# A change to a kernel

A Trainium2 kernel in raw Bass. Each change is traced through the code before it is run; then its result is given, and at the end why.

## The inputs

The reference program's inputs, by name, type and shape:

~~~text
x: float32 [8, 256, 256]
cond_1024: float32 [8, 256]
ctx_1024: float32 [8, 77, 256]
mask_BxS2_bf1: bool [8, 77]
mask_SxS_bk0: bool [256, 256]
L0_xcond_adaLN_W: float32 [256, 2304]
L0_xcond_adaLN_b: float32 [2304]
L0_xcond_norm1_w: float32 [256]
L0_xcond_qkv_W: float32 [256, 768]
L0_xcond_attn_out_W: float32 [256, 256]
L0_xcond_normc_w: float32 [256]
L0_xcond_cq_W: float32 [256, 256]
L0_xcond_ck_W: float32 [256, 256]
L0_xcond_cv_W: float32 [256, 256]
L0_xcond_co_W: float32 [256, 256]
L0_xcond_norm2_w: float32 [256]
L0_xcond_mlp_W1: float32 [256, 1024]
L0_xcond_mlp_b1: float32 [1024]
L0_xcond_mlp_W2: float32 [1024, 256]
L0_xcond_mlp_b2: float32 [256]
L1_xcond_w_ada: float32 [256, 2304]
L1_xcond_b_ada: float32 [2304]
L1_xcond_w_qkv: float32 [256, 768]
L1_xcond_b_qkv: float32 [768]
L1_xcond_w_so: float32 [256, 256]
L1_xcond_b_so: float32 [256]
L1_xcond_w_q: float32 [256, 256]
L1_xcond_b_q: float32 [256]
L1_xcond_w_kv: float32 [256, 512]
L1_xcond_b_kv: float32 [512]
L1_xcond_w_co: float32 [256, 256]
L1_xcond_b_co: float32 [256]
L1_xcond_w_m1: float32 [256, 2048]
L1_xcond_b_m1: float32 [2048]
L1_xcond_w_m2: float32 [1024, 256]
L1_xcond_b_m2: float32 [256]
L2_xcond_W_mod: float32 [256, 1536]
L2_xcond_b_mod: float32 [1536]
L2_xcond_W_qkv: float32 [256, 768]
L2_xcond_b_qkv: float32 [768]
L2_xcond_W_proj: float32 [256, 256]
L2_xcond_b_proj: float32 [256]
L2_xcond_W_qc: float32 [256, 256]
L2_xcond_b_qc: float32 [256]
L2_xcond_W_kvc: float32 [256, 512]
L2_xcond_b_kvc: float32 [512]
L2_xcond_W_cproj: float32 [256, 256]
L2_xcond_b_cproj: float32 [256]
L2_xcond_W_mlp1: float32 [256, 1024]
L2_xcond_b_mlp1: float32 [1024]
L2_xcond_W_mlp2: float32 [1024, 256]
L2_xcond_b_mlp2: float32 [256]
L3_xcond_ln_gamma: float32 [256]
L3_xcond_ln_beta: float32 [256]
L3_xcond_Wq: float32 [256, 256]
L3_xcond_Wk: float32 [256, 256]
L3_xcond_Wv: float32 [256, 256]
L3_xcond_router_W: float32 [768, 3]
L3_xcond_router_b: float32 [3]
L3_xcond_e_w1: float32 [3, 768, 512]
L3_xcond_e_b1: float32 [3, 512]
L3_xcond_e_w2: float32 [3, 512, 256]
L3_xcond_e_b2: float32 [3, 256]
L3_xcond_gate_w1: float32 [768, 256]
L3_xcond_gate_b1: float32 [256]
L3_xcond_gate_w2: float32 [256, 256]
L3_xcond_gate_b2: float32 [256]
L3_xcond_out_w: float32 [256, 256]
L3_xcond_out_b: float32 [256]
~~~

## The kernel

This version passes the check below. Parts that the changes do not touch are left out, as marked.

~~~python
from contextlib import ExitStack
import concourse.bass as bass
from concourse import mybir
ALU = mybir.AluOpType
ACT = mybir.ActivationFunctionType
F32 = mybir.dt.float32
U8 = mybir.dt.uint8
I32 = mybir.dt.int32
AX_X = mybir.AxisListType.X
P = 128
B, S, D = 8, 256, 256
SC = 77
SCP = 96
H, HD = 16, 16
CT = D // P
QT = S // P
HPT = P // HD
PAIR = 2
# ... lines 19 to 21 left out
E_N, RH = 3, 512
# ... lines 23 to 25 left out
SCALE = HD ** -0.5
# ... lines 27 to 30 left out
SELF = {0: (2, 2), 1: (4, 1), 2: (2, 2)}
# ... lines 32 to 34 left out
class Mark:
    def __init__(self, sem, per):
        self.sem, self.per, self.credit = sem, per, max(per)
    def base(self, l):
        return self.credit + TURNS * sum(self.per[:l])
    def of(self, l, i, k):
        return i * self.per[l] + (self.base(l) + k)
# ... lines 42 to 48 stand in the diff
    return [a, 2 * a, 2 * a + c, 2 * a + 2 * c]
def between(l):
# ... lines 51 to 59 stand in the diff
    m = [f"M{x}" for x in range(HT_N if l == 1 else HT_N // 2)]
    first = [(x, 0) for x in m]
    if l == 1:
        first[5:5] = [("T2", 1)]
    else:
        first[4:4] = [("T2", 1)]
    first[1:1] = [("OC", 1)]
    return first + [("MO", 0)] + [(x, 1) for x in m] + [("MO", 1)]
def projection_uses(l):
    both = lambda *names: [(n, j, o) for j in range(PAIR) for n, o in names]
    if l < 3:
        uses = both(("T0", "A"))
        uses += both(("K", "A" if l == 0 else "V"), ("Q", "A"), ("V0", "V"))
        owner = {"VC": "A", "O": "V", "T1": "A", "QC": "A", "OC": "V", "T2": "A", "MO": "V"}
        rest = [x for step in sorted(between(l)) for x in between(l)[step]] + tail(l)
        uses += [(n, j, owner.get(n, "V" if l == 1 else "A")) for n, j in rest]
    else:
        uses = both(("T0", "A"), ("VC", "A"))
        uses += both(("Q", "A")) + both(("S", "A")) + both(("PT", "A"))
        uses += both(("EV", "A")) + both(("RL", "A")) + both(("RT", "V"))
        uses += both(*[(f"M{m}", "A") for m in range(M3 // 2)])
        uses += both(*[(f"E{e}", "V") for e in range(E_N)])
        uses += both(("GO", "V")) + both(("RR", "A")) + both(("OUT", "V"))
    return uses
NSELF = [PAIR * groups(SELF[l][0]) for l in range(3)]
NCROSS = PAIR * groups(CROSS[0])
NG = [n + NCROSS for n in NSELF] + [0]
USES = [projection_uses(l) for l in range(4)]
INDEX = [{(n, j): k for k, (n, j, _) in enumerate(u)} for u in USES]
# ... lines 89 to 94 stand in the diff
           ("L1_xcond_b_qkv", 6), ("L1_xcond_b_q", 2), ("L1_xcond_b_kv", 4), ("L1_xcond_b_m1", 16),
           ("L2_xcond_b_qkv", 6), ("L2_xcond_b_qc", 2), ("L2_xcond_b_kvc", 4), ("L2_xcond_b_mlp1", 8),
           ("L3_xcond_ln_gamma", 2), ("L3_xcond_ln_beta", 2), ("L3_xcond_e_b1", 12), ("L3_xcond_gate_b1", 2)]
ROW, NROW = {}, 0
# ... lines 99 to 106 left out
KEY_BANKS = CT * ((B * SC + 511) // 512)
# ... lines 108 to 111 left out
def mod_rows(KM, l):
    n = (0, 9 * D, 18 * D, 24 * D)
    return KM[0:B].rearrange("p j c h s -> p (j c h s)")[:, n[l]:n[l + 1]]
def padded(VP, j, t, n):
    return VP[0:n, j, t].rearrange("p h e (u d) -> p h (e u) d", d=HD)[:, :, 0:4:3, :]
# ... lines 117 to 121 left out
def build(nc, a, out):
    A = lambda l, n: a[f"L{l}_xcond_{n}"]
    with ExitStack() as ctx:
        def sb(name, shape, dt=F32):
            return ctx.enter_context(nc.sbuf_tensor(name, shape, dt))
        def sem(name):
            return ctx.enter_context(nc.semaphore(name))
# ... lines 129 to 131 left out
        KM = sb("KM", [P, PAIR, CT, HPT, S])
# ... lines 133 to 138 left out
        kT = sb("kT", [P, PAIR, CT, S])
# ... lines 140 to 144 left out
        kcT = sb("kcT", [P, CT, B * SC])
# ... lines 146 to 153 left out
        maskS = sb("maskS", [P, QT, S])
        maskC = sb("maskC", [P, B, SC])
        maskCj = sb("maskCj", [P, PAIR, SC])
        maskSw = sb("maskSw", [P, QT * S // 4], I32)
        maskCw = sb("maskCw", [P, B * SC // 4], I32)
# ... lines 159 to 167 left out
        left1 = maskS[:, :, :].rearrange("p t k -> p (t k)")[:, 0:4 * SC].rearrange("p (h k) -> p h k", h=4)
        left2 = maskC[:, :, :].rearrange("p (n h) k -> p n h k", n=2)
        rden = sb("rden", [P, CT * S])
        sums = sb("sums", [P, PAIR, QT, H])
        rsum = sb("rsum", [P, QT, H])
        stats = sb("stats", [P, PAIR, QT, 6])
# ... lines 174 to 179 stand in the diff
        ranchor = sb("ranchor", [E_N, B + 1])
        ranc = sb("ranc", [E_N, PAIR])
        rb = sb("rb", [E_N, 1])
# ... lines 183 to 186 left out
        scratch = nc.dram_tensor("gate_rows", [3, B, 3 * D], F32, kind="Internal").ap()
        bank = [ctx.enter_context(nc.psum_tensor(f"bank{n}", [P, 512], F32)) for n in range(8)]
        pj, ps, pt, po, pn = bank[0:2], bank[2:4], bank[4:6], bank[6], bank[7]
# ... lines 190 to 195 stand in the diff
        s_phase = sem("engine_done_with_layer")
        s_pre_full = sem("prelude_bank_full")
        s_pre_empty = sem("prelude_bank_emptied_by_scalar")
        s_rows = sem("modulation_rows_bank_emptied_by_vector")
        s_pre_dve = sem("prelude_vector_step")
        s_pre_act = sem("prelude_scalar_step")
# ... lines 202 to 213 stand in the diff
        var_ready = mark("variance_ready", [2 * n for n in NLN])
        rstd_ready = mark("rstd_ready", [2 * n for n in NLN])
        xh_ready = mark("tokens_normalised", [2 * n for n in NLN])
        rope_ready = mark("rope_done", [4, 0, 0, 0])
        scored = mark("scores_ready", NG)
        maxed = mark("max_ready", NG)
        exped = mark("exp_ready", NG)
        chosen = mark("topk_applied", [0, NCROSS, 0, 0])
        turned = mark("probs_transposed", NG)
        copied = [mark(f"probsT_copied_{n}", [sum(by_vector(l, g) == (n == "vector") for g in range(NG[l])) for l in range(4)]) for n in ("scalar", "vector")]
        sums_turned = mark("denominators_transposed", [4, 4, 4, 0])
        sums_copied = mark("denominators_copied", [4, 4, 4, 0])
        spread = mark("denominators_spread", [4, 4, 4, 0])
        summed = mark("values_summed", NG)
        normed = mark("heads_normalised", [4, 4, 4, 0])
# ... lines 229 to 235 stand in the diff
        dve_own = mark("vector_own_step", DVE_LINKS)
        def region(buf, at, *shape):
            n = 1
# ... lines 239 to 243 left out
            elif len(shape) == 3:
# ... lines 245 to 261 left out
        W3 = lay(w_even, [("out", CT, D), ("e1a", E_N, CT, RH), ("g1a", CT, D), ("r", 4, E_N), ("ra", CT, E_N)])
# ... lines 263 to 266 left out
        kp = lambda w: w.rearrange("(k p) n -> p k n", p=P)
        LOADS = [
            [("qkv", "qkv_W"), ("so", "attn_out_W"), ("cq", "cq_W"), ("ck", "ck_W"), ("cv", "cv_W"), ("co", "co_W"), ("m1", "mlp_W1"), ("m2", "mlp_W2")],
# ... lines 270 to 276 stand in the diff
        VC = lambda l, name: ROW[f"L{l}_xcond_{name}"]
        BK = {1: VC(1, "b_qkv") + 2, 2: VC(2, "b_qkv") + 2}
        BV = {(1, 0): VC(1, "b_qkv") + 4, (2, 0): VC(2, "b_qkv") + 4, (1, 1): VC(1, "b_kv") + 2, (2, 1): VC(2, "b_kvc") + 2}
        BKC = {1: VC(1, "b_kv"), 2: VC(2, "b_kvc")}
        B1 = {0: VC(0, "mlp_b1"), 1: VC(1, "b_m1"), 2: VC(2, "b_mlp1")}
        MOD = {0: [(0, 1, 2), (3, 4, 5), (6, 7, 8)], 1: [(0, 1, 2), (3, 4, 5), (6, 7, 8)], 2: [(0, 1, 2), None, (3, 4, 5)]}
        def wait_full(eng, l, i, name, j):
            eng.wait_ge(full.sem, full.of(l, i, INDEX[l][name, j] + 1))
        def wait_taken(eng, l, i, name, j):
            k = INDEX[l][name, j]
            m = emptied[USES[l][k][2]]
            eng.wait_ge(m.sem, m.of(l, i, ORDER[l][k]))
        def wait_free(eng, l, i, name, j, *needs):
# ... lines 290 to 292 left out
            least = {owner: ORDER[l][last] - (0 if k >= 2 else emptied[owner].per[l])}
# ... lines 294 to 297 left out
            for owner, k_ in least.items():
                eng.wait_ge(emptied[owner].sem, emptied[owner].of(l, i, k_))
# ... lines 300 to 302 left out
        def wait_group(eng, m, l, i, n, start=0):
            if n >= start:
                eng.wait_ge(m.sem, m.of(l, i, n - start + 1))
            else:
                eng.wait_ge(m.sem, m.before(l, i, m.per[l] + n - start + 1))
        def wait_copied(eng, l, i, n):
            g = n % NG[l]
            m = copied[by_vector(l, g)]
# ... lines 311 to 317 stand in the diff
            g, per = n - NSELF[l] * cross, H // hg
            return cross, g // (QT * per), g // per % QT, g % per * hg, hg, kts, SCP if cross else kts * P, SCP if cross else P
        def layer_done(eng, l):
            eng.drain().then_inc(s_phase, 1)
            eng.wait_ge(s_phase, 5 * (l + 1))
        def hidden(j, l):
            if l == 3:
# ... lines 325 to 330 stand in the diff
            sp.dma_start(crow, a["cond_1024"]).then_inc(s_in, 16)
            ctx_tok = stage[0:SC, 0:B * D].rearrange("p (b d) -> p b d", b=B)
            sp.dma_start(ctx_tok, a["ctx_1024"].rearrange("b s d -> s b d")).then_inc(s_in, 16)
# ... lines 334 to 340 left out
            for l, n in enumerate(("adaLN_b", "b_ada", "b_mod")):
                sp.dma_start(mod_rows(KM, l), A(l, n).rearrange("(o n) -> o n", o=1).to_broadcast([B, ADA_N[l]])).then_inc(s_in, 16)
            for l, n in enumerate(("adaLN_W", "w_ada", "W_mod")):
                sp.dma_start(WA[str(l)], kp(A(l, n))).then_inc(s_ada[l], 16)
                if l == 0:
                    sp.dma_start(X[:, :, :, :].rearrange("p b t d -> p (b t) d"), a["x"].rearrange("b (t p) d -> p (b t) d", p=P)).then_inc(s_in, 16)
                    sp.dma_start(maskSw[:, :].rearrange("p (t k) -> p t k", t=QT), a["mask_SxS_bk0"].rearrange("(t p k) -> p t k", p=P, t=QT)).then_inc(s_in, 16)
                    sp.dma_start(maskCw[:, :], a["mask_BxS2_bf1"].rearrange("(o k) -> o k", o=1).to_broadcast([P, B * SC // 4])).then_inc(s_in, 16)
                    sp.dma_start(cosT[:, :], a["rope_cos"]).then_inc(s_in, 16)
                    sp.dma_start(sinT[:, :], a["rope_sin"]).then_inc(s_in, 16)
                    sp.dma_start(rb[:, :], A(3, "router_b").rearrange("(e o) -> e o", o=1)).then_inc(s_in, 16)
            for name, src in LOADS[0]:
                sp.dma_start(W[0][name], kp(A(0, src))).then_inc(s_w[0], 16)
            for l in range(3):
                sp.wait_ge(s_rows, ROWS_IN[l])
                for n, m in enumerate(MOD[l]):
                    g = (m or MOD[l][0])[2]
                    sp.dma_start(scratch[l, :, n * D:(n + 1) * D], mod_rows(KM, l)[:, g * D:(g + 1) * D]).then_inc(s_gates_out, 16)
# ... lines 359 to 361 left out
            for l in range(4):
                r = 0
                for n in BROWS[l]:
                    v = A(l, n)
# ... lines 366 to 368 left out
                    else:
                        sp.dma_start(brow[:, r, :], v.rearrange("(o n) -> o n", o=1).to_broadcast([P, D])).then_inc(s_brow, 16)
# ... lines 371 to 381 stand in the diff
                    sp.dma_start(W[3]["g1"], kp(A(3, "gate_w1")[0:4 * P, :])).then_inc(s_w[3], 16)
                    for e in range(E_N):
                        sp.dma_start(W[3]["e1"][:, e], kp(A(3, "e_w1")[e, 0:4 * P, :])).then_inc(s_w[3], 16)
                        sp.dma_start(W[3]["e2"][:, e], kp(A(3, "e_w2")[e])).then_inc(s_w[3], 16)
                else:
                    for name, src in LOADS[l + 1]:
                        sp.dma_start(W[l + 1][name], kp(A(l + 1, src))).then_inc(s_w[l + 1], 16)
                if l == 3:
                    with sp.Fori(0, TURNS) as i:
                        for j in range(PAIR):
                            sp.wait_ge(added.sem, added.of(3, i, j + 1))
                            sp.dma_start(out[bass.ds(i * PAIR + j, 1)].rearrange("o (t p) d -> p (o t) d", p=P),
                                         X[:, bass.ds(i * PAIR + j, 1)].rearrange("p o t d -> p (o t) d")).then_inc(s_out, 16)
                    sp.wait_ge(s_out, 16 * B)
                else:
                    sp.wait_ge(s_pre_empty, KEYS_IN[l])
                    with sp.Fori(0, TURNS) as i:
                        for j in range(PAIR):
# ... lines 400 to 421 stand in the diff
            pool.wait_ge(s_pre_pool, 1)
            nc.gpsimd.affine_select(out=ident[:, :], in_=ident[:, :], compare_op=ALU.not_equal, fill=1.0,
# ... lines 424 to 432 stand in the diff
            pool.wait_ge(s_gates_out, 16 * 9)
            for j in range(PAIR):
                nc.gpsimd.memset(KM[:, j].rearrange("p c h s -> p (c h s)"), 0.0).then_inc(s_const, 1)
            pool.drain().then_inc(s_phase, 1)
            pool.wait_ge(s_phase, 5)
            def inverse(l, i, k):
                pool.wait_ge(var_ready.sem, var_ready.of(l, i, k + 1))
                nc.gpsimd.tensor_tensor(rstd[:, k % 2, :], ve[:, k % 2, :], mhalf[:, 0:QT], ALU.pow).then_inc(rstd_ready.sem, 1)
            def pick(l, i, j):
                b = i * PAIR + j
                if l < 3:
                    last = emptied["A"]
                    k = INDEX[l]["T2", j]
                    pool.wait_ge(last.sem, last.before(l, i, ORDER[l][k]))
                    if l == 0:
                        nc.gpsimd.tensor_copy(maskCj[:, j, :], maskC[:, bass.ds(b, 1), :].rearrange("p o k -> p (o k)"))
                    nc.gpsimd.tensor_copy(cols[:, j, :], mods[:, l, :, bass.ds(b, 1)].rearrange("p c o -> p (c o)"))
                else:
                    pool.wait_ge(added.sem, added.before(l, i, j + 1))
                    nc.gpsimd.tensor_copy(anc[:, j, :], anchor[:, :, bass.ds(b, 1)].rearrange("p c o -> p (c o)"))
                    nc.gpsimd.tensor_copy(ranc[:, j:j + 1], ranchor[:, bass.ds(b, 1)])
                    nc.gpsimd.tensor_copy(kT[:, j, :, 0:SC], kcT[:, :, bass.ds(b * SC, SC)])
                src = ctxnT if l == 2 else ctxT
                nc.gpsimd.tensor_copy(cs[:, j, :, 0:SC], src[:, :, bass.ds(b * SC, SC)]).then_inc(picked.sem, 1)
# ... lines 457 to 463 stand in the diff
                        inverse(l, i + 1, k)
            for l in range(4):
# ... lines 466 to 472 left out
                turn(l, TURNS - 1, False)
                if l < 3:
# ... lines 475 to 480 stand in the diff
                uses[0] += 1
                if 1 <= u - 2 <= ROWS_IN[2]:
                    pe.wait_ge(s_rows, u - 2)
                elif u >= 2:
# ... lines 485 to 507 left out
            for l in range(3):
                pe.wait_ge(s_rows, ROWS_IN[l])
                b_ = pre_bank()
                rows = mod_rows(KM, l)
# ... lines 512 to 533 left out
            def context_keys(l):
                src = ctxnT if l == 2 else ctxT
                for c in range(CT):
                    for n in range(0, B * SC, 512):
                        w = min(512, B * SC - n)
                        b_ = pre_bank()
                        mm(b_[:, 0:w], [(W[l]["ck"][:, k, c * P:(c + 1) * P], src[:, k, n:n + w]) for k in range(CT)]).then_inc(s_pre_full, 1)
            def to_channels(l, i, j, n):
                pe.wait_ge(xh_ready.sem, xh_ready.of(l, i, 2 * n + j + 1))
# ... lines 543 to 560 left out
            def use(l, i, name, j):
# ... lines 562 to 564 left out
                if name == "VC":
                    pe.wait_ge(picked.sem, picked.of(l, i, j + 1))
                    b_ = wait_free(pe, l, i, "VC", j)
                    mm(b_[0:SCP, 0:D], [(cs[:, j, k, :], w["cv"][:, k, :]) for k in range(CT)]).then_inc(full.sem, 1)
                elif name in ("O", "OC"):
                    cross = name == "OC"
                    pe.wait_ge(normed.sem, normed.of(l, i, 2 * cross + j + 1))
                    tokens_out(l, i, name, j, w["co" if cross else "so"], 0, o)
                elif name in ("T1", "T2"):
                    to_channels(l, i, j, int(name[1]))
                elif name == "QC":
                    channels_out(l, i, "QC", j, w["cq"], 0, x, "T1")
                elif name == "MO":
# ... lines 578 to 580 left out
                elif l == 1:
                    m = int(name[1:])
                    b_ = wait_free(pe, l, i, name, j, "T2")
                    for half in range(2):
                        at = half * HID + m * P
                        last = mm(b_[:, half * S:(half + 1) * S], [(w["m1"][:, k, at:at + P], x(k)) for k in range(CT)])
                    last.then_inc(full.sem, 1)
                else:
                    channels_out(l, i, name, j, w["m1"], 2 * int(name[1:]) * P, x, "T2")
            def attentions(l, i):
                e = ends(l)
                for step in range(NG[l] + SUM_LAG):
                    if step < NG[l]:
                        n = step
                        cross, j, qt, h0, hg, kts, width, kp_ = parts(l, n)
                        if n in (0, *e):
                            if l == 0 and not cross:
# ... lines 598 to 604 stand in the diff
                            keys = KM[:, j, h // HPT, h % HPT, 0:SCP] if cross else (
                                KM[:, j, h // HPT, h % HPT, qt * P:(qt + 1) * P] if kts == 1 else KM[:, j, h // HPT, h % HPT, :])
                            last = nc.tensor.matmul(ps[n % 2][:, x * width:(x + 1) * width], qT[:, j, h // HPT, qt * P:(qt + 1) * P], keys, start=True, stop=True)
                        last.then_inc(scored.sem, 1)
                    if 0 <= step - 2 < NG[l]:
                        n = step - 2
                        cross, j, qt, h0, hg, kts, width, kp_ = parts(l, n)
                        if l == 1 and cross:
                            pe.wait_ge(chosen.sem, chosen.of(l, i, n - NSELF[l] + 1))
# ... lines 614 to 616 left out
                        for x in range(hg):
                            for k in range(kts):
                                at = (x * kts + k) * P
                                keys_ = SC if cross else P
                                last = nc.tensor.transpose(pt[n % 2][0:keys_, at:at + P], probs[:, n % 4, x * width + k * P:x * width + k * P + keys_], ident[:, :])
                        last.then_inc(turned.sem, 1)
                    if step - 2 in e:
                        k = e.index(step - 2)
                        pe.wait_ge(spread.sem, spread.of(l, i, k + 1))
                        for t in range(QT):
                            for c in range(CT):
                                last = nc.tensor.transpose(pn[:, c * S + t * P:c * S + (t + 1) * P], rden[:, t * D + c * P:t * D + (c + 1) * P], ident[:, :])
                        last.then_inc(sums_turned.sem, 1)
                    if 0 <= step - SUM_LAG < NG[l]:
                        n = step - SUM_LAG
                        cross, j, qt, h0, hg, kts, width, kp_ = parts(l, n)
                        if n in (0, *e):
                            k = 2 * cross + j
                            if k:
                                pe.wait_ge(normed.sem, normed.of(l, i, k))
                            else:
                                pe.wait_ge(normed.sem, normed.before(l, i, 4))
                            wait_taken(pe, l, i, "VC" if cross else "V0", j)
                        wait_copied(pe, l, i, n)
                        for x in range(0, hg, 2):
# ... lines 642 to 644 left out
                            for u in range(2):
                                for k in range(kts):
                                    kt = qt if (kts == 1 and not cross) else k
# ... lines 648 to 653 left out
            for l in range(3):
                w = W[l]
                pe.wait_ge(s_w[l], LOADED[l])
                context_keys(l)
                pe.wait_ge(s_pre_empty, KEYS_IN[l])
                with pe.Fori(0, TURNS) as i:
                    for j in range(PAIR):
                        to_channels(l, i, j, 0)
                    for j in range(PAIR):
                        x = lambda k: hT[:, j, k, :]
                        channels_out(l, i, "K", j, w["qkv"], D, x, "T0")
# ... lines 665 to 667 left out
                    for name, j in tail(l):
                        use(l, i, name, j)
                layer_done(pe, l + 1)
# ... lines 671 to 676 stand in the diff
                    lhs = W3["e1a"][:, m // 4, k, m % 4 * P:(m % 4 + 1) * P] if m < 4 * E_N else W3["g1a"][:, k, (m - 4 * E_N) * P:(m - 4 * E_N + 1) * P]
                    last = nc.tensor.matmul(b_[:, m * B:(m + 1) * B], lhs, cT[:, k, :], start=(k == 0), stop=(k == CT - 1))
            mm(b_[0:E_N, M3 * B:(M3 + 1) * B], [(W3["ra"][:, k, :], cT[:, k, :]) for k in range(CT)]).then_inc(s_pre_full, 1)
            pe.wait_ge(s_pre_empty, KEYS_IN[3] + 1)
            with pe.Fori(0, TURNS) as i:
                for j in range(PAIR):
                    to_channels(l, i, j, 0)
                    pe.wait_ge(picked.sem, picked.of(l, i, j + 1))
                    b_ = wait_free(pe, l, i, "VC", j)
# ... lines 686 to 688 left out
                for j in range(PAIR):
                    b_ = wait_free(pe, l, i, "S", j, "Q")
                    for t in range(QT):
                        last = mm(b_[:, t * SC:(t + 1) * SC], [(qT[:, j, k, t * P:(t + 1) * P], kT[:, j, k, 0:SC]) for k in range(CT)])
                    last.then_inc(full.sem, 1)
                for j in range(PAIR):
                    pe.wait_ge(dve3.sem, dve3.of(l, i, 3 + j))
                    b_ = wait_free(pe, l, i, "PT", j)
                    for t in range(QT):
                        last = nc.tensor.transpose(b_[0:SC, t * P:(t + 1) * P], probs[:, j, t * SC:(t + 1) * SC], ident[:, :])
                    last.then_inc(full.sem, 1)
                for j in range(PAIR):
                    b_ = wait_free(pe, l, i, "EV", j, "PT", "VC")
# ... lines 702 to 705 left out
                for j in range(PAIR):
                    b_ = wait_free(pe, l, i, "RL", j, "EV")
                    mm(b_[0:E_N, 0:S], [(W3["r"][:, k, :], comb(j)(k)) for k in range(4)]).then_inc(full.sem, 1)
# ... lines 709 to 734 left out
        def _(act):
# ... lines 736 to 752 left out
            for l in range(3):
                b_ = pre_bank()
                at = 0
                for n, m in enumerate(MOD[l]):
                    if m is None:
                        continue
                    for what in range(2):
                        o = mods[:, l, 4 * n + 2 * what:4 * n + 2 * what + 2, :]
                        src = b_[:, at:at + CT * B].rearrange("p (c b) -> p c b", c=CT)
# ... lines 762 to 791 left out
            def channels(l, i, j, n):
# ... lines 793 to 806 left out
                last.then_inc(emptied["A"].sem, 1)
            def queries(l, i, j, cross):
# ... lines 809 to 818 left out
                last.then_inc(emptied["A"].sem, 1)
            def use(l, i, name, j):
# ... lines 821 to 826 left out
                elif name[0] == "M" and name != "MO":
# ... lines 828 to 830 left out
                    if l == 1:
                        nc.scalar.activation(hid[:, m, :], b_[:, 0:S], ACT.Silu, bias=vec[:, B1[l] + m:B1[l] + m + 1]).then_inc(silu_done.sem, 1)
                    else:
# ... lines 834 to 836 left out
                        last.then_inc(emptied["A"].sem, 1)
            def attentions(l, i):
                e = ends(l)
                for step in range(NG[l] + SUM_LAG):
# ... lines 841 to 846 left out
                    if step < NG[l]:
                        n = step
                        cross, j, qt, h0, hg, kts, width, kp_ = parts(l, n)
# ... lines 850 to 857 left out
                    if step - 2 in e:
                        k = e.index(step - 2) + 1
                        act.wait_ge(sums_turned.sem, sums_turned.of(l, i, k))
# ... lines 861 to 863 left out
            def values(l, i, j):
                wait_full(act, l, i, "VC", j)
                b_ = bank_of(l, "VC", j)
                if l == 3:
                    last = copy_(V3(VP, j), b_[0:SCP, 0:D])
                else:
                    last = copy_(padded(VP, j, 0, SCP), b_[0:SCP, 0:D].rearrange("p (h e d) -> p h e d", e=2, d=HD))
                last.then_inc(emptied["A"].sem, 1)
            for l in range(3):
                context_keys(l)
                with act.Fori(0, TURNS) as i:
                    for j in range(PAIR):
                        act.wait_ge(picked.sem, picked.of(l, i, j + 1))
                        channels(l, i, j, 0)
                    for j in range(PAIR):
                        if l == 0:
                            wait_full(act, l, i, "K", j)
                            act.wait_ge(added.sem, added.before(l, i, 5 + j))
                            copy_(kT[:, j].rearrange("p c s -> p (c s)"), bank_of(l, "K", j)[:, :]).then_inc(emptied["A"].sem, 1)
                        queries(l, i, j, 0)
# ... lines 884 to 889 stand in the diff
            b_ = pre_bank()
            copy_(anchor[:, :, :].rearrange("p m b -> p (m b)"), b_[:, 0:M3 * B])
            nc.scalar.activation(ranchor[:, 0:B], b_[0:E_N, M3 * B:(M3 + 1) * B], ACT.Identity, bias=rb[:, 0:1]).then_inc(s_pre_empty, 1)
            with act.Fori(0, TURNS) as i:
# ... lines 894 to 898 left out
                for j in range(PAIR):
                    act.wait_ge(dve3.sem, dve3.of(l, i, 1 + j))
                    b_ = bank_of(l, "S", j)
                    for t in range(QT):
                        last = nc.scalar.activation(probs[:, j, t * SC:(t + 1) * SC], b_[:, t * SC:(t + 1) * SC], ACT.Exp,
                                                    bias=nmax[:, j, t:t + 1], accum_out=small[:, j, t, 0:1])
                    last.then_inc(emptied["A"].sem, 1)
                for j in range(PAIR):
                    wait_full(act, l, i, "PT", j)
                    copy_(probsT[0:SCP, j, 0:S], bank_of(l, "PT", j)[0:SCP, 0:S]).then_inc(emptied["A"].sem, 1)
                for j in range(PAIR):
                    wait_full(act, l, i, "EV", j)
                    copy_(qT[:, j].rearrange("p c s -> p (c s)"), bank_of(l, "EV", j)[:, :]).then_inc(emptied["A"].sem, 1)
                for j in range(PAIR):
                    act.wait_ge(picked.sem, picked.of(l, i, j + 1))
                    wait_full(act, l, i, "RL", j)
                    ident_(logT[:, j, :], bank_of(l, "RL", j)[0:E_N, 0:S], bias=ranc[:, j:j + 1]).then_inc(emptied["A"].sem, 1)
                for j in range(PAIR):
                    wait_taken(act, l, i, "RT", j)
                    for t in range(QT):
                        last = nc.scalar.activation(rp[:, j, t, :], rp[:, j, t, :], ACT.Exp, accum_out=small[:, j, t, 1:2])
                    last.then_inc(act3.sem, 1)
                for j in range(PAIR):
                    hid = hidden(j, l)
                    for m in range(M3 // 2):
                        wait_full(act, l, i, f"M{m}", j)
                        b_ = bank_of(l, f"M{m}", j)
                        for x in range(2):
                            k = 2 * m + x
                            last = nc.scalar.activation(hid[:, k, :], b_[:, x * S:(x + 1) * S], ACT.Silu, bias=anc[:, j, k:k + 1])
                        last.then_inc(emptied["A"].sem, 1)
                for j in range(PAIR):
                    wait_taken(act, l, i, "GO", j)
                    g = kT[:, j].rearrange("p c s -> p (c s)")
                    nc.scalar.activation(g, g, ACT.Tanh, scale=0.5).then_inc(act3.sem, 1)
                for j in range(PAIR):
                    wait_full(act, l, i, "RR", j)
# ... lines 936 to 942 stand in the diff
                links[0] += 1
                ins.then_inc(dve_own.sem, 1)
            def settle():
                l, i = where
                dve.wait_ge(dve_own.sem, dve_own.of(l, i, links[0]))
# ... lines 948 to 955 left out
            ctx_tok = stage[0:SC, 0:B * D].rearrange("p (b d) -> p b d", b=B)
            st = rden[0:SC, 32:32 + 6 * B].rearrange("p (b s) -> p b s", b=B)
            mvc = rden[0:SC, 128:128 + 2 * B].rearrange("p (b s) -> p b s", b=B)
# ... lines 959 to 962 left out
            pre_link(nc.vector.tensor_scalar(rden[0:SC, 8:16], mvc[:, :, 1], EPS[2], None, ALU.add))
# ... lines 964 to 967 left out
            for l in range(3):
                for n in range(0, ADA_N[l], 512):
                    w = min(512, ADA_N[l] - n)
                    dve.wait_ge(s_pre_full, uses[0] + 1)
                    b_ = pj[uses[0] % 2]
                    uses[0] += 1
# ... lines 974 to 980 stand in the diff
            dve.drain().then_inc(s_phase, 1)
            dve.wait_ge(s_phase, 5)
            def statistics(l, i, j, n):
                b = i * PAIR + j
                hold(dve)
                for t in range(QT):
                    link(nc.vector.bn_stats(stats[:, j, t, :], X[:, bass.ds(b, 1), t, :].rearrange("p o d -> p (o d)")))
                settle()
                hold(dve)
# ... lines 990 to 993 left out
            def normalise(l, i, j, n):
                b = i * PAIR + j
                dve.wait_ge(rstd_ready.sem, rstd_ready.of(l, i, 2 * n + j + 1))
                for t in range(QT):
                    last = nc.vector.tensor_scalar(xh[:, j, t, :], X[:, bass.ds(b, 1), t, :].rearrange("p o d -> p (o d)"),
                                                   mv[:, j, t, 0:1], rstd[:, j, t:t + 1], ALU.subtract, ALU.mult)
                last.then_inc(xh_ready.sem, 1)
            def residual(l, i, j, n, name):
# ... lines 1002 to 1004 left out
                u = kT[:, j].rearrange("p c s -> p (c s)").rearrange("p (t d) -> p t d", t=QT)
# ... lines 1006 to 1009 left out
                if n == 0:
                    dve.wait_ge(gates_in[j].sem, gates_in[j].of(l, i, 16))
# ... lines 1012 to 1022 left out
                dve.wait_ge(added.sem, added.of(l, i, 2 * n + j + 1))
            def rope(l, i, j, name):
# ... lines 1025 to 1037 left out
                nc.vector.tensor_tensor(r, r, swap, ALU.add).then_inc(rope_ready.sem, 1)
            def keys(l, i, j):
                wait_full(dve, l, i, "K", j)
# ... lines 1041 to 1050 left out
            def spread_sums(l, i, j, cross):
                wait_group(dve, exped, l, i, ends(l)[2 * cross + j] - 1)
                if l == 1 and cross:
                    dve.wait_ge(chosen.sem, chosen.of(l, i, ends(l)[2 + j] - NSELF[l]))
# ... lines 1055 to 1057 left out
                nc.vector.tensor_copy(o, rsum[:, :, :].unsqueeze(3).to_broadcast([P, QT, H, HD])).then_inc(spread.sem, 1)
            def heads_out(l, i, j, cross):
                wait_group(dve, summed, l, i, ends(l)[2 * cross + j] - 1)
                o = oT[:, j].rearrange("p c s -> p (c s)")
                bias = BV.get((l, cross))
                dve.wait_ge(sums_copied.sem, sums_copied.of(l, i, 2 * cross + j + 1))
# ... lines 1064 to 1079 left out
            def maxima(l, i, n):
                cross, j, qt, h0, hg, kts, width, kp_ = parts(l, n)
                wait_group(dve, scored, l, i, n)
# ... lines 1083 to 1111 left out
            def strike(l, i, n):
                cross, j, qt, h0, hg, kts, width, kp_ = parts(l, n)
# ... lines 1114 to 1146 left out
            def turn(l, i, more):
# ... lines 1148 to 1159 left out
                    for name, j in tail(l):
# ... lines 1161 to 1164 left out
                        elif name == "MO":
# ... lines 1166 to 1168 left out
                            if j == 0 and more:
                                for x in range(PAIR):
                                    statistics(l, i + 1, x, 0)
                                wait_taken(dve, l, i, "T2", PAIR - 1)
                                for x in range(PAIR):
                                    normalise(l, i + 1, x, 0)
                        elif l == 1 and name[0] == "M":
                            hid, m = hidden(j, l), int(name[1:])
                            dve.wait_ge(silu_done.sem, silu_done.of(l, i, j * HT_N + m + 1))
                            b_ = bank_of(l, name, j)
                            c = B1[l] + HT_N + m
                            nc.vector.scalar_tensor_tensor(hid[:, m, :], b_[:, S:2 * S], vec[:, c:c + 1], hid[:, m, :], ALU.add, ALU.mult).then_inc(emptied["V"].sem, 1)
# ... lines 1181 to 1200 left out
            def last_layer(l, i, more):
                links[0] = FIRST
                where[:] = [l, i]
                for j in range(PAIR):
                    wait_full(dve, l, i, "S", j)
                    sc = bank_of(l, "S", j)[:, 0:QT * SC].rearrange("p (t k) -> p t k", t=QT)
                    nc.vector.tensor_reduce(nmax[:, j, 0:QT], sc, AX_X, ALU.max, negate=True).then_inc(dve3.sem, 1)
                for j in range(PAIR):
                    wait_taken(dve, l, i, "S", j)
# ... lines 1210 to 1221 left out
                for j in range(PAIR):
                    act3_k = 1 + j
                    dve.wait_ge(act3.sem, act3.of(l, i, act3_k))
# ... lines 1225 to 1254 left out
                for j in range(PAIR):
# ... lines 1256 to 1258 left out
                    dve.wait_ge(act3.sem, act3.of(l, i, 3 + j))
# ... lines 1260 to 1295 left out
~~~

## The check

Each version is built for the chip and then run in the instruction-level simulator with its race detector on. The run must end, and the outputs must be finite and agree with the reference within bounds. A version can fail by a data race, a semaphore race, a deadlock, NaN or inf, wrong values, a read of memory that it has not written, or a refusal by the build. The simulator fills memory that was never written with NaN and refuses most reads of bytes that still belong to an earlier tile. The race detector takes semaphore waits and drains, with what follows from them, as order. Queue order serves between TensorE's matmuls and transposes, except in the row-tile case below; on another engine it does not order a compute instruction's write after an earlier compute instruction's read, whatever the distance. It also counts as data races, when nothing orders them, two engines on one PSUM bank and 32-partition quadrant, reads included; two matmuls from different row tiles of one tiling mode into one bank and quadrant; and two Pool instructions in which different Q7 cores both read or both write the same 16 partitions, the cores being counted from each operand's start partition. A wait on an engine's compute instruction covers its earlier compute instructions. Most reads of SBUF or PSUM bytes last written under another tensor's name are refused, padding included.

## Change 1, to the kernel above

~~~diff
--- before.py
+++ after.py
@@ -42,7 +42,9 @@
     def before(self, l, i, k):
         return i * self.per[l] + (self.base(l) - self.per[l] + k)
 SUM_LAG = 4
-VALUES_AT, OUT_AT, TURN_AT, QUERY_AT = SUM_LAG - 1, SUM_LAG, 6, 7
+VALUES_AT, OUT_AT = SUM_LAG - 1, SUM_LAG
+TURN_AT = (((8, 6), (6, 6), (8, 6)), (10, 9, 10))
+SP_HEADS = 5
 RES_LAG, NORM_LAG = 0, 1
 def ends(l):
     a, c = NSELF[l] // 2, NCROSS // 2
@@ -51,9 +53,9 @@
     e = ends(l)
     at = {}
     for j in range(PAIR):
-        for d, name in ((VALUES_AT, "VC"), (OUT_AT, "O"), (TURN_AT, "T1"), (QUERY_AT, "QC")):
+        for d, name in ((VALUES_AT, "VC"), (OUT_AT, "O"), (TURN_AT[0][l][j], "T1"), (TURN_AT[0][l][j] + 1, "QC")):
             at.setdefault(e[j] + d, []).append((name, j))
-    for d, name in ((OUT_AT, "OC"), (TURN_AT, "T2")):
+    for d, name in ((OUT_AT, "OC"), (TURN_AT[1][l], "T2")):
         at.setdefault(e[2] + d, []).append((name, 0))
     return at
 def tail(l):
@@ -89,6 +91,8 @@
 ORDER = [[sum(x[2] == u[k][2] for x in u[:k + 1]) for k in range(len(u))] for u in USES]
 COUNT = {o: [sum(x[2] == o for x in u) for u in USES] for o in "AV"}
 NLN = (3, 3, 3, 1)
+KEY_HEADS = (range(0, SP_HEADS), range(SP_HEADS, HPT))
+KEY_DMAS = [len(h) for h in KEY_HEADS]
 def by_vector(l, n):
     return n % 2 == 1 and not (l == 1 and n >= NSELF[l])
 VECTORS = [("L0_xcond_norm1_w", 2), ("L0_xcond_normc_w", 2), ("L0_xcond_norm2_w", 2), ("L0_xcond_mlp_b1", 8),
@@ -174,6 +178,7 @@
         mv = sb("mv", [P, PAIR, QT, 2])
         ve = sb("ve", [P, PAIR, QT])
         rstd = sb("rstd", [P, PAIR, QT])
+        warm = sb("warm", [P, 1])
         mhalf = sb("mhalf", [P, 8])
         anchor = gates[:, 0, 1, 0:M3 * B].rearrange("p (m b) -> p m b", b=B)
         anc = sb("anc", [P, PAIR, M3])
@@ -190,6 +195,7 @@
         s_in = sem("inputs_landed")
         s_ada = [sem(f"ada_landed{l}") for l in range(3)]
         s_w = [sem(f"weights_landed{l}") for l in range(4)]
+        s_w3 = sem("more_weights_landed3")
         s_brow = sem("bias_rows_landed")
         s_const = sem("constants_made")
         s_mask = sem("masks_made")
@@ -202,12 +208,14 @@
         s_pre_pool = sem("prelude_pool_step")
         s_gates_out = sem("gate_rows_stored")
         s_out = sem("outputs_stored")
-        s_held = [sem("tensor_held"), sem("vector_held")]
-        vector_engine = [None]
+        s_held = {}
         credited = []
-        def mark(name, per):
+        def mark(name, per, credit=True):
             m = Mark(sem(name), tuple(per))
-            credited.append(m)
+            if credit:
+                credited.append(m)
+            else:
+                m.credit = 0
             return m
         full = mark("projection_bank_full", [len(u) for u in USES])
         emptied = {"A": mark("bank_emptied_by_scalar", COUNT["A"]), "V": mark("bank_emptied_by_vector", COUNT["V"])}
@@ -229,7 +237,7 @@
         added = mark("residual_added", [6, 6, 6, 2])
         picked = mark("batch_columns_copied", [2, 2, 2, 2])
         gates_in = [mark(f"gates_landed{j}", [16, 16, 16, 0]) for j in range(PAIR)]
-        keys_in = [mark(f"masked_keys_landed{j}", [256, 256, 256, 0]) for j in range(PAIR)]
+        keys_in = [[mark(f"masked_keys_landed{j}_{q}", [2 * 16 * KEY_DMAS[q]] * 3 + [0], credit=q == 0) for q in range(2)] for j in range(PAIR)]
         act3 = mark("layer3_scalar_step", [0, 0, 0, 4])
         silu_done = mark("silu_ready", [0, PAIR * HT_N, 0, 0])
         dve3 = mark("layer3_vector_step", [0, 0, 0, 4])
@@ -270,7 +278,7 @@
             [("qkv", "w_qkv"), ("so", "w_so"), ("cq", "w_q"), ("ckv", "w_kv"), ("co", "w_co"), ("m1", "w_m1"), ("m2", "w_m2")],
             [("qkv", "W_qkv"), ("so", "W_proj"), ("cq", "W_qc"), ("ckv", "W_kvc"), ("co", "W_cproj"), ("m1", "W_mlp1"), ("m2", "W_mlp2")],
         ]
-        LOADED = [16 * len(x) for x in LOADS] + [16 * 18]
+        LOADED = [16 * len(x) for x in LOADS] + [16 * 11]
         BROWS = [["mlp_b2"], ["b_so", "b_co", "b_m2"], ["b_proj", "b_cproj", "b_mlp2"], ["e_b2", "gate_b2", "out_b"]]
         BROW_AT = [{2: 0}, {0: 0, 1: 1, 2: 2}, {0: 0, 1: 1, 2: 2}]
         BROW_N = [16 * len(x) for x in BROWS]
@@ -311,7 +319,7 @@
             k = sum(by_vector(l, x) == by_vector(l, g) for x in range(g + 1))
             eng.wait_ge(m.sem, m.of(l, i, k) if n >= 0 else m.before(l, i, k))
         def hold(eng):
-            eng.sem_inc(s_held[eng is vector_engine[0]], 1)
+            eng.sem_inc(s_held[eng], 1)
         def parts(l, n):
             cross = n >= NSELF[l]
             hg, kts = CROSS if cross else SELF[l]
@@ -325,6 +333,19 @@
                 return KM[:, j].rearrange("p c h s -> p (c h) s")
             buf = probs if j == 0 else probsT
             return buf[:, :, :].rearrange("p a (b s) -> p (a b) s", s=S)
+        def mask_keys(eng, l, i, cross, j, q):
+            if cross:
+                wait_group(eng, scored, l, i, ends(l)[j] - 1)
+            elif l == 0:
+                eng.wait_ge(rope_ready.sem, rope_ready.of(l, i, 2 * j + 1))
+            else:
+                wait_taken(eng, l, i, "K", j)
+            if q:
+                hold(eng)
+            for h in KEY_HEADS[q]:
+                rows = slice(HD * h, HD * (h + 1))
+                src = kcT[rows, :, bass.ds((i * PAIR + j) * SC, SC)] if cross else kT[rows, j, :, :]
+                eng.dma_start(KM[rows, j, :, h, 0:SC if cross else S], src).then_inc(keys_in[j][q].sem, 16)
         block = ctx.enter_context(nc.Block())
         @block.sync
         def _(sp):
@@ -371,11 +392,11 @@
                         r += 1
                 if l == 3:
                     for e in range(E_N):
-                        sp.dma_start(W3["e1a"][:, e], A(3, "e_w1")[e, 4 * P:6 * P, :].rearrange("(k p) n -> p k n", p=P)).then_inc(s_w[3], 16)
-                    sp.dma_start(W3["g1a"], kp(A(3, "gate_w1")[4 * P:6 * P, :])).then_inc(s_w[3], 16)
-                    sp.dma_start(W3["r"], kp(A(3, "router_W")[0:4 * P, :])).then_inc(s_w[3], 16)
-                    sp.dma_start(W3["ra"], kp(A(3, "router_W")[4 * P:6 * P, :])).then_inc(s_w[3], 16)
-                    sp.dma_start(W3["out"], kp(A(3, "out_w"))).then_inc(s_w[3], 16)
+                        sp.dma_start(W3["e1a"][:, e], A(3, "e_w1")[e, 4 * P:6 * P, :].rearrange("(k p) n -> p k n", p=P)).then_inc(s_w3, 16)
+                    sp.dma_start(W3["g1a"], kp(A(3, "gate_w1")[4 * P:6 * P, :])).then_inc(s_w3, 16)
+                    sp.dma_start(W3["r"], kp(A(3, "router_W")[0:4 * P, :])).then_inc(s_w3, 16)
+                    sp.dma_start(W3["ra"], kp(A(3, "router_W")[4 * P:6 * P, :])).then_inc(s_w3, 16)
+                    sp.dma_start(W3["out"], kp(A(3, "out_w"))).then_inc(s_w3, 16)
                 elif l == 2:
                     for n, src in (("ck", "Wk"), ("cv", "Wv"), ("wq", "Wq"), ("g2", "gate_w2")):
                         sp.dma_start(W[3][n], kp(A(3, src))).then_inc(s_w[3], 16)
@@ -400,22 +421,14 @@
                             sp.wait_ge(added.sem, added.before(l, i, 5 + j))
                             sp.dma_start(gates[:, j].rearrange("p g d -> p (g d)"),
                                          scratch[l, bass.ds(i * PAIR + j, 1), :].to_broadcast([P, 3 * D])).then_inc(gates_in[j].sem, 16)
-                        for j in range(PAIR):
-                            if l == 0:
-                                sp.wait_ge(rope_ready.sem, rope_ready.of(l, i, 2 * j + 1))
-                            else:
-                                wait_taken(sp, l, i, "K", j)
-                            for h in range(HPT):
-                                sp.dma_start(KM[HD * h:HD * (h + 1), j, :, h, :], kT[HD * h:HD * (h + 1), j, :, :]).then_inc(keys_in[j].sem, 16)
-                        for j in range(PAIR):
-                            wait_group(sp, scored, l, i, (j + 1) * NSELF[l] // 2 - 1)
-                            for h in range(HPT):
-                                sp.dma_start(KM[HD * h:HD * (h + 1), j, :, h, 0:SC],
-                                             kcT[HD * h:HD * (h + 1), :, bass.ds((i * PAIR + j) * SC, SC)]).then_inc(keys_in[j].sem, 16)
+                        for cross in range(2):
+                            for j in range(PAIR):
+                                mask_keys(sp, l, i, cross, j, 0)
                 if l < 3:
                     layer_done(sp, l + 1)
         @block.gpsimd
         def _(pool):
+            s_held[pool] = sem("pool_held")
             for m in credited:
                 pool.sem_inc(m.sem, m.credit)
             nc.gpsimd.memset(ident[:, :], 0.0).then_inc(s_pre_pool, 1)
@@ -424,9 +437,10 @@
                                     base=0, pattern=[[-1, P]], channel_multiplier=1).then_inc(s_const, 1)
             nc.gpsimd.memset(mods[:, :, :, :].rearrange("p l c b -> p (l c b)"), 0.0).then_inc(s_const, 1)
             nc.gpsimd.memset(cs[:, :, :, :].rearrange("p j c k -> p (j c k)"), 0.0).then_inc(s_pre_pool, 1)
+            nc.gpsimd.memset(warm[:, :], 0.0).then_inc(s_pre_pool, 1)
             nc.gpsimd.memset(mhalf[:, :], -0.5).then_inc(s_pre_pool, 1)
             nc.gpsimd.memset(VP[:, :].rearrange("p j t h e w -> p (j t h e w)"), 0.0).then_inc(s_const, 1)
-            pool.wait_ge(s_pre_pool, 3)
+            pool.wait_ge(s_pre_pool, 4)
             pool.wait_ge(s_pre_dve, PRE_DVE_VAR)
             nc.gpsimd.tensor_tensor(rden[0:SC, 16:24], rden[0:SC, 8:16], mhalf[0:SC, :], ALU.pow).then_inc(s_pre_pool, 1)
             pool.wait_ge(s_pre_full, PRE_MODS)
@@ -457,7 +471,12 @@
             def turn(l, i, more):
                 for j in range(PAIR):
                     pick(l, i, j)
+                if l < 3:
+                    for j in range(PAIR):
+                        mask_keys(pool, l, i, 0, j, 1)
                 for k in range(2, 2 * NLN[l]):
+                    if k < 4:
+                        mask_keys(pool, l, i, 1, k - 2, 1)
                     inverse(l, i, k)
                 if more:
                     for k in range(PAIR):
@@ -475,6 +494,7 @@
                     layer_done(pool, l + 1)
         @block.tensor
         def _(pe):
+            s_held[pe] = sem("tensor_held")
             uses = [0]
             def pre_bank():
                 u = uses[0]
@@ -598,7 +618,8 @@
                                 pe.wait_ge(rope_ready.sem, rope_ready.of(l, i, 2 * j + 2))
                             else:
                                 wait_taken(pe, l, i, "QC" if cross else "Q", j)
-                            pe.wait_ge(keys_in[j].sem, keys_in[j].of(l, i, 256 if cross else 128))
+                            for q in range(2):
+                                pe.wait_ge(keys_in[j][q].sem, keys_in[j][q].of(l, i, 16 * KEY_DMAS[q] * (1 + cross)))
                         wait_group(pe, exped, l, i, n - 2)
                         for x in range(hg):
                             h = h0 + x
@@ -671,6 +692,7 @@
             l, w = 3, W[3]
             pe.wait_ge(s_w[3], LOADED[3])
             context_keys(3)
+            pe.wait_ge(s_w3, 16 * 7)
             b_ = pre_bank()
             for m in range(M3):
                 for k in range(CT):
@@ -884,6 +906,7 @@
                     attentions(l, i)
                     for name, j in tail(l):
                         use(l, i, name, j)
+                    nc.scalar.activation(warm[:, :], warm[:, :], ACT.Exp)
                 layer_done(act, l + 1)
             l = 3
             context_keys(3)
@@ -936,7 +959,7 @@
                     copy_(hT[:, j].rearrange("p c s -> p (c s)"), bank_of(l, "RR", j)[:, :]).then_inc(emptied["A"].sem, 1)
         @block.vector
         def _(dve):
-            vector_engine[0] = dve
+            s_held[dve] = sem("vector_held")
             links = [0]
             where = [None, None]
             def link(ins):
@@ -974,7 +997,7 @@
                     r = mod_rows(KM, l)[:, n:n + w]
                     nc.vector.tensor_tensor(r, b_[0:B, 0:w], r, ALU.add).then_inc(s_rows, 1)
             dve.wait_ge(s_pre_full, PRE_RAW)
-            dve.wait_ge(s_pre_pool, 4)
+            dve.wait_ge(s_pre_pool, 5)
             for b in range(B):
                 pre_link(nc.vector.tensor_scalar(ctx_tok[:, b, :], ctx_tok[:, b, :], mvc[:, b, 0:1], rden[0:SC, 16 + b:17 + b], ALU.subtract, ALU.mult), False)
             assert pre[0] == PRE_DVE_CTX, pre[0]
~~~

### Trace

1. Hunks in order.
- `TURN_AT` becomes per layer and per j; `SP_HEADS = 5`; `QUERY_AT` goes.
- `between` uses `TURN_AT[0][l][j]`, that value plus 1, and `TURN_AT[1][l]`.
- `KEY_HEADS`, `KEY_DMAS` = [5, 3].
- New SBUF tile `warm` [128, 1] fp32.
- New semaphore `s_w3`; `s_held` becomes a dict; `mark` gets `credit`.
- `keys_in[j][q]`, per layer 160 (q=0) and 96 (q=1).
- `LOADED[3]` goes from 16*18 to 16*11.
- `hold` looks up by engine; `mask_keys` is new.
- Seven layer-3 loads move to `s_w3`.
- SP keeps heads 0-4; Pool takes heads 5-7 inside `turn`.
- Pool memsets `warm`; its wait rises to 4, and the Vector wait to 5.
- PE waits on both `keys_in` parts, and on `s_w3` for 16*7.
- ACT runs `activation(warm, warm, ACT.Exp)` at the end of each turn of layers 0-2.

2. Does the new step table keep every projection inside the loop? With QT=2 and H=16, layer 0 has hg=2, so 16 groups per j. `CROSS` is left out; `left2` with h=4 and width SCP=96 (5*96=480 fits a bank, 8*96 does not) points to hg=4, c=8. Then e = [16, 32, 40, 48] for layers 0 and 2, and [8, 16, 24, 32] for layer 1.
Layer 0: VC 19, O 20, T1 24, QC 25; VC 35, O 36, T1 38, QC 39; OC 44, T2 50. The loop runs `range(NG[l] + SUM_LAG)` = 0..51, so 50 runs.
Layer 1: T1 14, QC 15; T1 22, QC 23; OC 28, T2 33, inside 0..35.
Each QC precedes its cross group (25<32, 39<40, 15<16, 23<24). The sequence VC, O, T1, QC, VC, O, T1, QC, OC, T2 is the old one, and `USES` is derived from the same `between`, so the bank alternation is unchanged.

3. Do the `keys_in` counts agree? q=0: `len(h)`=5 DMAs of 16 give 80 for self and 80 for cross, 160 per turn. The PE wait is `16 * KEY_DMAS[q] * (1 + cross)`, 80 then 160. q=1: 48 then 96. Credit is 160 for q=0, added by Pool through `credited`; for q=1 `m.credit = 0`, so turn 0 waits for 48, turn 1 for 144, and the last turn of layer 0 for 3*96+96=384. Layer 1 has base 4*96=384, first wait 432. The cross DMAs of j wait for `scored` up to `ends(l)[j] - 1`, whose matmuls come after the PE self wait. Cross increments therefore cannot fill the self wait. The counts agree.

4. Are the split DMA accesses ordered? The self write of KM[j] in turn i+1 follows rope on K (layer 0) or the taken K. Both follow a PE projection issued after turn i's cross scores, and a wait on an engine's compute instruction covers its earlier compute instructions. The cross write follows the last self score of that j. Later reuse of kT[j] by `residual` lies beyond scores that waited for both q. Shapes: `KM[rows, j, :, h, 0:S]` is 16 x 2 x 256 against `kT[rows, j, :, :]`, the same; cross is 16 x 2 x 77 on both sides. Heads 5-7 use rows 80..127; heads 0-4 use rows 0..79; disjoint.

5. Can Pool block in a cycle? Its order is pick 0, pick 1, self masks 0 and 1, cross mask 0, inverse 2, cross mask 1, inverse 3, inverses 4 and 5, then the next turn's 0 and 1.
- Self masks need K, which needs T0, whose inverses 0 and 1 came earlier (turn 0's lie at left-out lines).
- Cross mask 0 needs score 15 of layer 0, while inverse 2 follows O at step 20 and serves T1 at 24.
- Cross mask 1 needs score 31; inverse 2 before it is met by O at 20, and inverse 3 by O at 36.
- PE first needs cross mask 1 at step 40.
In layer 1 the same comparisons give 7 against 12, 15 against 20, and need at 24. No cycle appears.

6. `hold(pool)`: `s_held[pool]` is set at the top of the Pool function, before use; likewise pe and dve. SP calls only q=0, which skips `hold`. No printed line waits on these.

7. Prelude counts: ident 1, cs 2, warm 3, mhalf 4, pow 5. Pool waits for 4 before pow reads `mhalf`; Vector waits for 5 before reading rden[16:24]. They agree.

8. Weights: on `s_w3`, three e1a, then g1a, r, ra, out, which is 7. On `s_w[3]`, four of ck/cv/wq/g2, one g1, three e1, three e2, which is 11. `context_keys(3)` needs only ck, and the anchors reading `e1a`, `g1a`, `ra` follow the new wait. It closes.

9. `warm` ordering: is the first read of written bytes? ACT waits `picked` each turn, incremented by Pool after its memset and its wait at 4. Is a turn's write ordered after the previous read? Later ACT increments of `emptied["A"]` release PE, whose `full` ACT then waits on; that chain covers the earlier activation. It is no race and no unwritten read.

10. `warm` values: input and output are the same tile, and nothing printed resets it after the one memset to 0.0. With B=8 and PAIR=2 each layer has four turns. Layer 0: exp(0)=1; exp(1)=2.718; exp(2.718)=15.15; exp(15.15)=3.8e6. Layer 1, turn 0: exp(3.8e6). fp32 overflows above about exp(88.7), so this writes inf on all 128 partitions. Later turns take exp(inf); by the Trainium skill's ScalarE page the special result of exp for +Inf is +Inf. Twelve trips run in all, so the overflow is certain on any schedule.

11. Does inf reach an output? `warm` is read only by this instruction in the printed lines, so outputs stay untouched. It is still a non-finite value produced on the way, by an ordinary instruction in the simulator. Whether the run is stopped on it rests on how far the finiteness test reaches; the Trainium skill does not say.

12. Weighing: the schedule, counts, ordering and weights close on the printed lines. The one certain defect is the iterated exponential, infinite at the fifth trip, in the first turn of layer 1. The forecast is an inf met on the way, with a pass remaining possible if only outputs are tested.

Verdict before the run: it produces NaN or inf (chance of passing: 30 in 100).

### Result

The version produced NaN or inf.

~~~text
NonfiniteError: dt.float32@warm_set:[[1, 128], [1, 1]]_acted has 128 nonfinite elements, 100%
~~~

## Trying a fix

Step 10 found it: the message's `warm_set`, 128 nonfinite elements, 100%, is `warm` across its 128 partitions. Contrary to step 11's doubt, an intermediate counts. The repair must keep the Exp but bound its feedback; `scale=-1.0` does so on that line without new ordering.

~~~diff
--- before.py
+++ after.py
@@ -907,5 +907,5 @@
                     for name, j in tail(l):
                         use(l, i, name, j)
-                    nc.scalar.activation(warm[:, :], warm[:, :], ACT.Exp)
+                    nc.scalar.activation(warm[:, :], warm[:, :], ACT.Exp, scale=-1.0)
                 layer_done(act, l + 1)
             l = 3
~~~

With the sign turned, `warm` goes 0, 1, 0.368, 0.692 and stays between 0 and 1 for all twelve trips. Operands, engine order and semaphore counts are unchanged, so the patch adds no dependency. The remaining risk is a fault that the stop hid: the later turns of layer 1, layer 2 with its Pool-issued key DMAs, and layer 3 with `s_w3`. Their printed counts close, so a pass is likely. Chance of passing: 86 in 100.

The patched version passed the check.

The pass confirms that the bounded recurrence stays finite and that no later fault stops the run; the patched version was not run on a chip. This cures the fault: the Exp runs on every trip of layers 0 to 2, with no added wait, and nothing of the change is given up. Reading the constant `mhalf[:, 0:1]` instead of `warm` is another possible mend at the same line.

## Why change 1 failed

An activation's nonfinite result is refused even in a scratch tile: that rule comes from the run. The kernel before the change has no `warm`.

On a chip (not run), the tile would hold inf too; the ScalarE page maps +Inf to +Inf for exp. No printed line reads `warm` elsewhere, so the outputs would be unharmed: only the checker objects.

The trace in hindsight. The forecast was right, and step 10 decided it.

Step 11 left open how far the finiteness test reaches; the message settles that it covers a tile that no other printed instruction reads. The group sizes in step 2 rest on left-out lines (`groups`, `CROSS`), as do turn 0's inverses in step 5. The patched version keeps those schedules, counts and splits, so its pass agrees with steps 2 to 9 for the simulator.

To carry over. When an added instruction in a loop writes the tile that it reads, such as a table-warming activation, iterate its value over all trips of all loops. An activation's scratch result that nothing else reads must still stay finite under this check.
